# Reordering the scalar engine's per-step work in the context phase (projection evacuation, weight copies, absolute sums)

A Trainium2 kernel in raw Bass, reviewed for correctness before it was run.

## The reference

~~~python
import numpy as np
import jax
import jax.numpy as jnp
def _softmax(x, axis=-1):
    return jax.nn.softmax(x, axis=axis)
def _gelu(x):
    return jax.nn.gelu(x, approximate=True)
def _silu(x):
    return jax.nn.silu(x)
def _sigmoid(x):
    return jax.nn.sigmoid(x)
def _layernorm(x, axis=-1, eps=1e-05):
    m = jnp.mean(x, axis=axis, keepdims=True)
    v = jnp.var(x, axis=axis, keepdims=True)
    return (x - m) / jnp.sqrt(v + eps)
def _scatter_add(tgt, idx, src, axis=0):
    return tgt.at[idx].add(src)
def _segment_sum(src, seg, n):
    return jax.ops.segment_sum(src, seg, n)
kernel_name = 'mk_flamingo_gated_d2_seqx_r4_e5627a'
def setup_inputs(seed: int=0):
    np.random.seed(seed)
    _w = jnp.asarray
    def _rec_inputs():
        import jax
        import jax.numpy as jnp
        _rk = jax.random.key(seed)
        x = -0.000125 + 0.9999 * jax.random.normal(jax.random.fold_in(_rk, 1), (4, 512, 512), jnp.float32)
        _lenS = 512 - jax.random.randint(jax.random.fold_in(_rk, 7), (4,), 0, max(1, 512 // 4) + 1, jnp.int32)
        _lenS2 = 1024 - jax.random.randint(jax.random.fold_in(_rk, 8), (4,), 0, max(1, 1024 // 4) + 1, jnp.int32)
        _ctx_2048P = jax.random.normal(jax.random.fold_in(_rk, 11), (4, 16, 512), jnp.float32)
        _ctx_2048c = jax.random.dirichlet(jax.random.fold_in(_rk, 511), 0.3 * jnp.ones((16,), jnp.float32), (4, 1024))
        _ctx_2048t = jnp.einsum('bsk,bkd->bsd', _ctx_2048c, _ctx_2048P)
        _ctx_2048t = _ctx_2048t * jax.lax.rsqrt(jnp.mean(jnp.square(_ctx_2048t)) + 1e-12) * 0.953939
        ctx_2048 = -0.000514642 + 1.00011 * (_ctx_2048t + 0.3 * jax.random.normal(jax.random.fold_in(_rk, 611), (4, 1024, 512), jnp.float32))
        _validS = jnp.arange(512)[None, :] < _lenS[:, None]
        _validS2 = jnp.arange(1024)[None, :] < _lenS2[:, None]
        _causal = jnp.tril(jnp.ones((512, 512), dtype=bool))
        mask_BxS2_bk0 = jnp.logical_not(jnp.broadcast_to(_validS2[:, :], (4, 1024)))
        _g = jax.random.normal(jax.random.fold_in(_rk, 9001), (2, 2), jnp.float32)
        _g = jnp.sign(_g) * jnp.maximum(jnp.abs(_g), 1.0) + (_g == 0) * 1.0
        g_xattn = _g[0]
        g_ffn = _g[1]
        return (x, ctx_2048, mask_BxS2_bk0, g_xattn, g_ffn)
    x, ctx_2048, mask_BxS2_bk0, g_xattn, g_ffn = _rec_inputs()
    def _L0_xattn_setup():
        import jax, jax.numpy as jnp
        import numpy as np
        key = jax.random.key(seed)
        k1, k2, k3 = jax.random.split(key, 3)
        B, S, D, M = (8, 512, 512, 128)
        hidden_states = jax.random.normal(k1, (B, S, D), dtype=jnp.float32)
        memory_tokens = jax.random.normal(k2, (B, M, D), dtype=jnp.float32)
        memory_mask = jax.random.randint(k3, (B, M), 0, 2).astype(jnp.bool_)
        return {'hidden_states': hidden_states, 'memory_tokens': memory_tokens, 'memory_mask': memory_mask}
    _L0_xattn_all = _L0_xattn_setup()
    _L0_xattn_in = {k: v for k, v in _L0_xattn_all.items() if k in ()}
    del _L0_xattn_all
    def _L0_ffn_setup():
        import jax, jax.numpy as jnp
        import numpy as np
        EPS = 1e-05
        def _weight_quant(w):
            s = 1.0 / jnp.clip(jnp.mean(jnp.abs(w)), EPS, None)
            return jnp.clip(jnp.round(w * s), -1.0, 1.0) / s
        def _act_quant(x):
            s = 127.0 / jnp.clip(jnp.max(jnp.abs(x), axis=-1, keepdims=True), EPS, None)
            return jnp.clip(jnp.round(x * s), -128.0, 127.0) / s
        def bitlinear(x, w):
            wq = w + jax.lax.stop_gradient(_weight_quant(w) - w)
            xq = x + jax.lax.stop_gradient(_act_quant(x) - x)
            return xq @ wq.T
        key = jax.random.key(seed)
        k = jax.random.split(key, 5)
        B, S, H, E, D = (4, 1024, 512, 8, 512)
        x = jax.random.normal(k[0], (B, S, H), dtype=jnp.float32)
        router_w = jax.random.normal(k[1], (E, H), dtype=jnp.float32) * 0.02
        wg = jax.random.normal(k[2], (E, D, H), dtype=jnp.float32) * 0.02
        wu = jax.random.normal(k[3], (E, D, H), dtype=jnp.float32) * 0.02
        wd = jax.random.normal(k[4], (E, H, D), dtype=jnp.float32) * 0.02
        return {'x': x, 'router_w': router_w, 'wg': wg, 'wu': wu, 'wd': wd}
    _L0_ffn_all = _L0_ffn_setup()
    _L0_ffn_in = {k: v for k, v in _L0_ffn_all.items() if k in ('router_w', 'wg', 'wu', 'wd')}
    del _L0_ffn_all
    def _L1_xattn_setup():
        import jax, jax.numpy as jnp
        import numpy as np
        D_MODEL = 512
        NUM_HEADS = 16
        HEAD_DIM = D_MODEL // NUM_HEADS
        key = jax.random.key(seed)
        ks = jax.random.split(key, 10)
        B, S, T = (4, 1024, 256)
        s = 1.0 / np.sqrt(D_MODEL)
        inp = {'query': jax.random.normal(ks[0], (B, S, D_MODEL), jnp.float32), 'key_value': jax.random.normal(ks[1], (B, T, D_MODEL), jnp.float32), 'Wq': jax.random.normal(ks[2], (D_MODEL, D_MODEL), jnp.float32) * s, 'bq': jnp.zeros((D_MODEL,), jnp.float32), 'Wk': jax.random.normal(ks[3], (D_MODEL, D_MODEL), jnp.float32) * s, 'bk': jnp.zeros((D_MODEL,), jnp.float32), 'Wv': jax.random.normal(ks[4], (D_MODEL, D_MODEL), jnp.float32) * s, 'bv': jnp.zeros((D_MODEL,), jnp.float32), 'Wo': jax.random.normal(ks[5], (D_MODEL, D_MODEL), jnp.float32) * s, 'bo': jnp.zeros((D_MODEL,), jnp.float32)}
        return inp
    _L1_xattn_all = _L1_xattn_setup()
    _L1_xattn_in = {k: v for k, v in _L1_xattn_all.items() if k in ('Wq', 'bq', 'Wk', 'bk', 'Wv', 'bv', 'Wo', 'bo')}
    del _L1_xattn_all
    def _L1_ffn_setup():
        import jax, jax.numpy as jnp
        import numpy as np
        E, D_MODEL, D_FF = (8, 512, 2048)
        B, CAP = (4, 256)
        key = jax.random.key(seed)
        k_x, k_w1, k_w2 = jax.random.split(key, 3)
        scale = 0.02
        x = jax.random.normal(k_x, (B, E * CAP, D_MODEL), dtype=jnp.float32)
        w1 = jax.random.normal(k_w1, (E, D_MODEL, D_FF), dtype=jnp.float32) * scale
        b1 = jnp.zeros((E, D_FF), dtype=jnp.float32)
        w2 = jax.random.normal(k_w2, (E, D_FF, D_MODEL), dtype=jnp.float32) * scale
        b2 = jnp.zeros((E, D_MODEL), dtype=jnp.float32)
        return {'x': x, 'w1': w1, 'b1': b1, 'w2': w2, 'b2': b2}
    _L1_ffn_all = _L1_ffn_setup()
    _L1_ffn_in = {k: v for k, v in _L1_ffn_all.items() if k in ('w1', 'b1', 'w2', 'b2')}
    del _L1_ffn_all
    return {'x': x, 'ctx_2048': ctx_2048, 'mask_BxS2_bk0': mask_BxS2_bk0, 'g_xattn': g_xattn, 'g_ffn': g_ffn, 'L0_ffn_router_w': _L0_ffn_in['router_w'], 'L0_ffn_wg': _L0_ffn_in['wg'], 'L0_ffn_wu': _L0_ffn_in['wu'], 'L0_ffn_wd': _L0_ffn_in['wd'], 'L1_xattn_Wq': _L1_xattn_in['Wq'], 'L1_xattn_bq': _L1_xattn_in['bq'], 'L1_xattn_Wk': _L1_xattn_in['Wk'], 'L1_xattn_bk': _L1_xattn_in['bk'], 'L1_xattn_Wv': _L1_xattn_in['Wv'], 'L1_xattn_bv': _L1_xattn_in['bv'], 'L1_xattn_Wo': _L1_xattn_in['Wo'], 'L1_xattn_bo': _L1_xattn_in['bo'], 'L1_ffn_w1': _L1_ffn_in['w1'], 'L1_ffn_b1': _L1_ffn_in['b1'], 'L1_ffn_w2': _L1_ffn_in['w2'], 'L1_ffn_b2': _L1_ffn_in['b2']}
def reference(x, ctx_2048, mask_BxS2_bk0, g_xattn, g_ffn, L0_ffn_router_w, L0_ffn_wg, L0_ffn_wu, L0_ffn_wd, L1_xattn_Wq, L1_xattn_bq, L1_xattn_Wk, L1_xattn_bk, L1_xattn_Wv, L1_xattn_bv, L1_xattn_Wo, L1_xattn_bo, L1_ffn_w1, L1_ffn_b1, L1_ffn_w2, L1_ffn_b2):
    import jax
    import jax.numpy as jnp
    def _L0_xattn_ref(hidden_states, memory_tokens, memory_mask):
        import jax, jax.numpy as jnp
        import numpy as np
        B, S, D = hidden_states.shape
        scale = 1.0 / jnp.sqrt(jnp.asarray(D, hidden_states.dtype))
        scores = jnp.einsum('bsd,bmd->bsm', hidden_states, memory_tokens) * scale
        neg_inf = jnp.asarray(-1e+30, scores.dtype)
        scores = jnp.where(memory_mask[:, None, :], scores, neg_inf)
        attn = jax.nn.softmax(scores, axis=-1)
        readout = jnp.einsum('bsm,bmd->bsd', attn, memory_tokens)
        valid_b = jnp.any(memory_mask, axis=-1)
        out = jnp.where(valid_b[:, None, None], readout, jnp.zeros_like(readout))
        return out
    def _L0_ffn_ref(x, router_w, wg, wu, wd):
        import jax, jax.numpy as jnp
        import numpy as np
        EPS = 1e-05
        def _weight_quant(w):
            s = 1.0 / jnp.clip(jnp.mean(jnp.abs(w)), EPS, None)
            return jnp.clip(jnp.round(w * s), -1.0, 1.0) / s
        def _act_quant(x):
            s = 127.0 / jnp.clip(jnp.max(jnp.abs(x), axis=-1, keepdims=True), EPS, None)
            return jnp.clip(jnp.round(x * s), -128.0, 127.0) / s
        def bitlinear(x, w):
            wq = w + jax.lax.stop_gradient(_weight_quant(w) - w)
            xq = x + jax.lax.stop_gradient(_act_quant(x) - x)
            return xq @ wq.T
        B, S, H = x.shape
        E = wg.shape[0]
        logits = jnp.einsum('bsh,eh->bse', x, router_w)
        idx = jnp.argmax(logits, axis=-1).reshape(-1)
        xf = x.reshape(-1, H)
        out = jnp.zeros_like(xf)
        for e in range(E):
            g = bitlinear(xf, wg[e])
            u = bitlinear(xf, wu[e])
            y = bitlinear(jnp.square(jax.nn.relu(g)) * u, wd[e])
            out = out + jnp.where((idx == e)[:, None], y, 0.0)
        return out.reshape(B, S, H)
    def _L1_xattn_ref(query, key_value, Wq, bq, Wk, bk, Wv, bv, Wo, bo):
        import jax, jax.numpy as jnp
        import numpy as np
        D_MODEL = 512
        NUM_HEADS = 16
        HEAD_DIM = D_MODEL // NUM_HEADS
        B, S, _ = query.shape
        T = key_value.shape[1]
        Q = query @ Wq.T + bq
        K = key_value @ Wk.T + bk
        V = key_value @ Wv.T + bv
        Q = Q.reshape(B, S, NUM_HEADS, HEAD_DIM).transpose(0, 2, 1, 3)
        K = K.reshape(B, T, NUM_HEADS, HEAD_DIM).transpose(0, 2, 1, 3)
        V = V.reshape(B, T, NUM_HEADS, HEAD_DIM).transpose(0, 2, 1, 3)
        scale = 1.0 / np.sqrt(HEAD_DIM).astype(np.float32)
        scores = jnp.einsum('bhsd,bhtd->bhst', Q, K) * scale
        attn = jax.nn.softmax(scores, axis=-1)
        ctx = jnp.einsum('bhst,bhtd->bhsd', attn, V)
        ctx = ctx.transpose(0, 2, 1, 3).reshape(B, S, D_MODEL)
        return ctx @ Wo.T + bo
    def _L1_ffn_ref(x, w1, b1, w2, b2):
        import jax, jax.numpy as jnp
        import numpy as np
        E, D_MODEL, D_FF = (8, 512, 2048)
        B, CAP = (4, 256)
        Bsz, T, d = x.shape
        nE = w1.shape[0]
        cap = T // nE
        xe = x.reshape(Bsz, nE, cap, d)
        h = jnp.einsum('becd,edf->becf', xe, w1) + b1[:, None, :]
        h = jax.nn.gelu(h, approximate=False)
        out = jnp.einsum('becf,efd->becd', h, w2) + b2[:, None, :]
        return out.reshape(Bsz, T, d)
    x = x + jnp.tanh(g_xattn[0]) * _L0_xattn_ref(_layernorm(x, axis=-1), ctx_2048, mask_BxS2_bk0)
    x = x + jnp.tanh(g_ffn[0]) * _L0_ffn_ref(_layernorm(x, axis=-1), L0_ffn_router_w, L0_ffn_wg, L0_ffn_wu, L0_ffn_wd)
    x = x + jnp.tanh(g_xattn[1]) * _L1_xattn_ref(_layernorm(x, axis=-1), ctx_2048, L1_xattn_Wq, L1_xattn_bq, L1_xattn_Wk, L1_xattn_bk, L1_xattn_Wv, L1_xattn_bv, L1_xattn_Wo, L1_xattn_bo)
    x = x + jnp.tanh(g_ffn[1]) * _L1_ffn_ref(_layernorm(x, axis=-1), L1_ffn_w1, L1_ffn_b1, L1_ffn_w2, L1_ffn_b2)
    return x
_drawn_inputs = setup_inputs
def setup_inputs(seed=0):
    import zlib
    import numpy as np
    out = dict(_drawn_inputs(seed))
    spreads = {'g_ffn': (-1.0, 0.6),
     'L1_xattn_bq': (0.0, 2.0),
     'L1_xattn_bk': (0.0, 2.0),
     'L1_xattn_bv': (0.0, 0.8),
     'L1_xattn_bo': (0.0, 2.0),
     'L1_ffn_b1': (0.0, 0.8),
     'L1_ffn_b2': (0.0, 2.0)}
    factors = {'L0_ffn_router_w': 8.0,
     'L0_ffn_wg': 8.0,
     'L0_ffn_wu': 8.0,
     'L0_ffn_wd': 8.0,
     'L1_xattn_Wq': 8.0,
     'L1_xattn_Wk': 8.0,
     'L1_xattn_Wv': 3.311,
     'L1_xattn_Wo': 3.218,
     'L1_ffn_w1': 8.0,
     'L1_ffn_w2': 7.728}
    for name, (base, spread) in spreads.items():
        noise = np.random.default_rng([zlib.crc32(name.encode()), seed]).standard_normal(out[name].shape)
        drawn = base * np.exp(spread * noise) if base else spread * noise
        out[name] = jnp.asarray(drawn.astype(out[name].dtype))
    for name, factor in factors.items():
        out[name] = (out[name] * factor).astype(out[name].dtype)
    return out
~~~

## The kernel before

This version passed the check below.

Parts that the change does not touch are left out, as marked.

~~~python
from contextlib import ExitStack
import concourse.bass as bass
from concourse import mybir
F32 = mybir.dt.float32
BF16 = mybir.dt.bfloat16
ACT = mybir.ActivationFunctionType
ALU = mybir.AluOpType
AX_X = mybir.AxisListType.X
P = 128
B, S, D = 4, 512, 512
T = 1024
KC = D // P
NH, HD = 16, 32
VW = 3 * HD
E = 8
NT = B * S // P
EPS = 1e-5
MAGIC = 1.5 * 2.0 ** 23
DW = D + 8
QD = 4
def three_products(a_hi, a_lo, b_hi, b_lo):
    return ((a_hi, b_hi), (a_hi, b_lo), (a_lo, b_hi))
def context_phase(nc, sem, ctx, wk, bk, wv, keys_dram, values_dram, ident, ctxN, ctxT, x, xres, moments,
                  gate_x, gate_f, gates, weights, wt_dram, means):
    NW = 3 * E
    AFTER_SUM, AFTER_TERN = 2, 5
    w32 = xres[:, 0:3 * QD, :].rearrange("p (s k) d -> p s k d", k=KC)
    tern = xres[:, 3 * QD:, :].rearrange("p k d -> p (k d)").bitcast(BF16).rearrange("p (s k d) -> p s k d", s=2, k=KC)
    scratch = ctxT[:, 0:KC, B * T - D:]
    NQ = B * T // (QD * P)
    ctx_v = ctx.rearrange("b (h u p) d -> (b h) p u d", u=QD, p=P)
    keys_v = keys_dram.rearrange("q r (c p) t -> q c p r t", p=P)
    values_v = values_dram.rearrange("b (h u p) n -> (b h) u p n", u=QD, p=P)
    with ExitStack() as c:
        sb = lambda name, shape, dt: c.enter_context(nc.sbuf_tensor(name, shape, dt))
        rows32 = sb("c_rows32", [P, 2, QD, D], F32)
        wT = sb("c_wT", [P, 2, 2 * KC, D], BF16)
        bias = sb("c_bias", [P, KC], F32)
        kst = sb("c_kst", [P, 2, 2, 512], BF16)
        vst = sb("c_vst", [P, 2, NH, VW], BF16)
        psT = c.enter_context(nc.psum_tensor("c_psT", [P, 2, 2 * KC, P], BF16))
        wout = sb("c_wout", [P, 2, KC, 2 * P], BF16)
        onesf = sb("c_onesf", [P, P], F32)
        absum = sb("c_absum", [P, NW], F32)
        rmean = sb("c_rmean", [P, NW], F32)
        psG = c.enter_context(nc.psum_tensor("c_psG", [P, 4, 512], F32))
        psW = c.enter_context(nc.psum_tensor("c_psW", [P, 2, KC, P], BF16))
        psA = c.enter_context(nc.psum_tensor("c_psA", [P, 512], F32))
        onesf_set = sem("c_onesf_set")
        w_loaded = [sem(f"c_w_loaded{i}") for i in range(3)]
        abs_done, summed, mean_ready, rmean_ready = sem("c_abs_done"), sem("c_summed"), sem("c_mean_ready"), sem("c_rmean_ready")
        scaled, clamped, cast = sem("c_scaled"), sem("c_clamped"), sem("c_cast")
        w_xposed, w_copied = sem("c_w_xposed"), sem("c_w_copied")
        w_stored = [sem(f"c_w_stored{i}") for i in range(2)]
        rows_loaded = [sem(f"c_rows_loaded{i}") for i in range(2)]
        bias_loaded = sem("c_bias_loaded")
        hi_done = sem("c_hi_done")
        lo_done = sem("c_lo_done")
        xposed = sem("c_xposed")
        even_copied = sem("c_even_copied")
        odd_copied = sem("c_odd_copied")
        gemm_done = sem("c_gemm_done")
        hi_out = sem("c_hi_out")
        lo_out = sem("c_lo_out")
        ones_set = sem("c_ones_set")
        ident_zero, ident_ready = sem("c_ident_zero"), sem("c_ident_ready")
        x_loaded = [sem(f"c_x_loaded{i}") for i in range(B)]
        x_stats = sem("c_x_stats")
        x_moments = sem("c_x_moments")
        stats = sb("c_stats", [P, NT, 6], F32)
        gates_loaded, tanh_done = sem("c_gates_loaded"), sem("c_tanh_done")
        raw_gates = sb("c_raw_gates", [P, 4], F32)
        k_stored = [sem(f"c_k_stored{i}") for i in range(2)]
        v_stored = [sem(f"c_v_stored{i}") for i in range(2)]
        def summed_at(s):
            i = (s - AFTER_SUM) // 2
            return i if s % 2 == AFTER_SUM % 2 and 0 <= i < NW else None
        def half_at(s):
            return s - AFTER_TERN if 0 <= s - AFTER_TERN < 2 * NW else None
        with nc.Block() as block:
            @block.gpsimd
            def _(pool):
                nc.gpsimd.memset(ident[:, :], 0.0).then_inc(ident_zero, 1)
                pool.wait_ge(ident_zero, 1)
                nc.gpsimd.affine_select(out=ident[:, :], in_=ident[:, :], compare_op=ALU.not_equal, fill=1.0,
                                        base=0, pattern=[[-1, P]], channel_multiplier=1).then_inc(ident_ready, 1)
                nc.gpsimd.memset(vst[:, :, :, 2 * HD:VW], 1.0).then_inc(ones_set, 1)
                nc.gpsimd.memset(onesf[:, :], 1.0).then_inc(onesf_set, 1)
            @block.sync
            def _(sp):
                def load(j, slot, src):
                    sp.dma_start(rows32[:, slot, :, :], src).then_inc(rows_loaded[slot], 16)
                def store(s):
                    q, n = divmod(s, 8)
                    k = n % QD
                    sp.wait_ge(lo_out, s + 5)
                    if n < QD:
                        sp.dma_start(keys_v[q:q + 1, k].rearrange("o p r t -> p (o r) t"),
                                     kst[:, k % 2, :, :]).then_inc(k_stored[k % 2], 16)
                    else:
                        sp.dma_start(values_v[q:q + 1, k].rearrange("o p n -> p (o n)"),
                                     vst[:, k % 2, :, :].rearrange("p h w -> p (h w)")).then_inc(v_stored[k % 2], 16)
                def load_weights(i):
                    if i >= 3:
                        sp.wait_ge(cast, i - 2)
                    sp.dma_start(w32[:, i % 3, :, :], weights[i % 3][i // 3].rearrange("(u p) d -> p u d", p=P)
                                 ).then_inc(w_loaded[i % 3], 16)
                def store_weights(h):
                    i, r = divmod(h, 2)
                    sp.wait_ge(w_copied, h + 1)
                    sp.dma_start(wt_dram[i // 3, :, i % 3, :, r * 2 * P:(r + 1) * 2 * P],
                                 wout[:, r, :, :]).then_inc(w_stored[r], 16)
                def load_x(b):
                    if b < 3:
                        sp.wait_ge(cast, NW - 2 + b)
                    else:
                        sp.wait_ge(w_xposed, 2 * NW)
                    sp.dma_start(xres[:, 4 * b:4 * b + 4, :],
                                 x[b].rearrange("(u p) d -> p u d", p=P)).then_inc(x_loaded[b], 16)
                def load_ctx(j, slot):
                    sp.wait_ge(lo_done, (j - 1) * QD)
                    load(j, slot, ctx_v[bass.ds(j - 2, 1)].rearrange("o p u d -> p (o u) d"))
                for k in range(2):
                    sp.sem_inc(k_stored[k], 16)
                    sp.sem_inc(v_stored[k], 16)
                load(0, 0, wk.rearrange("(u p) d -> p u d", p=P))
                load(1, 1, wv.rearrange("(u p) d -> p u d", p=P))
                sp.dma_start(bias[:, :], bk.rearrange("(c p) -> p c", p=P),
                             allow_slow_non_contiguous=True).then_inc(bias_loaded, 16)
                for i, g in enumerate((gate_x, gate_f)):
                    sp.dma_start(raw_gates[:, 2 * i:2 * i + 2],
                                 g.rearrange("(o n) -> o n", o=1).to_broadcast([P, 2])).then_inc(gates_loaded, 16)
                load_ctx(2, 0)
                for i in range(3):
                    load_weights(i)
                load_ctx(3, 1)
                load_ctx(4, 0)
                for s in range(8 * NQ):
                    if s % 8 == 0 and s // 8 + 5 < NQ + 2:
                        load_ctx(s // 8 + 5, (s // 8 + 5) % 2)
                    store(s)
                    if (h := half_at(s)) is not None:
                        store_weights(h)
                    if (i := summed_at(s)) is not None and i + 3 < NW:
                        load_weights(i + 3)
                    for b in range(B):
                        if s == 2 * NW + (1, 1, 1, AFTER_TERN)[b]:
                            load_x(b)
                for r in range(2):
                    sp.wait_ge(w_stored[r], 16 * NW)
                for k in range(2):
                    sp.wait_ge(k_stored[k], 16 * (2 * NQ + 1))
                    sp.wait_ge(v_stored[k], 16 * (2 * NQ + 1))
            def split_views(j, par, u):
                t = (j + 6) * QD + u if isinstance(j, int) and j < 2 else (j - 2) * QD + u
                return (ctxN[:, bass.ds(t, 1), 0, :].rearrange("p o d -> p (o d)"),
                        ctxN[:, bass.ds(t, 1), 1, :].rearrange("p o d -> p (o d)"))
            def copy_view(j, u):
                if isinstance(j, int) and j < 2:
                    return wT[:, j, :, u * P:(u + 1) * P]
                return ctxT[:, :, bass.ds(((j - 2) * QD + u) * P, P)]
            @block.scalar
            def _(act):
                def split(j, par):
                    act.wait_ge(rows_loaded[par], (j // 2 + 1) * 16)
                    for u in range(QD):
                        nc.scalar.copy(split_views(j, par, u)[0], rows32[:, par, u, :]).then_inc(hi_done, 1)
                def copy(j):
                    for u in (0, 2):
                        act.wait_ge(xposed, j * QD + u + 1)
                        nc.scalar.copy(copy_view(j, u), psT[:, 0, :, :]).then_inc(even_copied, 1)
                def evacuate(q, n):
                    k = n % QD
                    act.wait_ge(gemm_done, q * 8 + n + 1)
                    if n < QD:
                        act.wait_ge(k_stored[k % 2], q * 32 + k // 2 * 16 + 16)
                        nc.scalar.activation(kst[:, k % 2, 0, :], psG[:, k, :], ACT.Identity,
                                             bias=bias[:, k:k + 1]).then_inc(hi_out, 1)
                    else:
                        act.wait_ge(v_stored[k % 2], q * 32 + k // 2 * 16 + 16)
                        nc.scalar.copy(vst[:, k % 2, :, 0:HD],
                                       psG[:, k, :].rearrange("p (h w) -> p h w", h=NH)).then_inc(hi_out, 1)
                def w_copy(h):
                    act.wait_ge(w_xposed, h + 1)
                    if h >= 2:
                        act.wait_ge(w_stored[h % 2], h // 2 * 16)
                    nc.scalar.copy(wout[:, h % 2, :, :].rearrange("p k (u s) -> p u k s", s=P), psW[:, :, :, :]).then_inc(w_copied, 1)
                def total(i):
                    act.wait_ge(w_loaded[i % 3], i // 3 * 16 + 16)
                    nc.scalar.activation(scratch, w32[:, i % 3, :, :], ACT.Abs,
                                         accum_out=absum[:, i:i + 1]).then_inc(abs_done, 1)
                act.sem_inc(even_copied, 1)
                act.wait_ge(bias_loaded, 16)
                act.wait_ge(ones_set, 1)
                split(0, 0)
                split(1, 1)
                copy(0)
                split(2, 0)
                copy(1)
                split(3, 1)
                copy(2)
                for q in range(NQ):
                    if q + 3 < NQ + 2:
                        if q + 3 == NQ + 1:
                            act.wait_ge(abs_done, NW)
                        copy(q + 3)
                    if q + 4 < NQ + 2:
                        split(q + 4, q % 2)
                    for n in range(8):
                        s = 8 * q + n
                        evacuate(q, n)
                        if (h := half_at(s)) is not None:
                            w_copy(h)
                        if s % 2 == 0 and s // 2 < NW:
                            total(s // 2)
                act.wait_ge(gates_loaded, 32)
                nc.scalar.activation(gates[:, :], raw_gates[:, :], ACT.Tanh).then_inc(tanh_done, 1)
            @block.vector
            def _(dve):
                def split(j, par):
                    for u in range(QD):
                        dve.wait_ge(hi_done, j * QD + u + 1)
                        hi, lo = split_views(j, par, u)
                        nc.vector.tensor_tensor(lo, rows32[:, par, u, :], hi, ALU.subtract).then_inc(lo_done, 1)
                def copy(j):
                    for u in (1, 3):
                        dve.wait_ge(xposed, j * QD + u + 1)
                        nc.vector.tensor_copy(copy_view(j, u), psT[:, 1, :, :]).then_inc(odd_copied, 1)
                def evacuate(q, n):
                    k = n % QD
                    dve.wait_ge(hi_out, q * 8 + n + 1)
                    if n < QD:
                        nc.vector.scalar_tensor_tensor(kst[:, k % 2, 1, :], psG[:, k, :], bias[:, k:k + 1],
                                                       kst[:, k % 2, 0, :], ALU.add, ALU.subtract).then_inc(lo_out, 1)
                    else:
                        nc.vector.tensor_tensor(vst[:, k % 2, :, HD:2 * HD],
                                                psG[:, k, :].rearrange("p (h w) -> p h w", h=NH),
                                                vst[:, k % 2, :, 0:HD], ALU.subtract).then_inc(lo_out, 1)
                def ternary(i):
                    v, m, mean = nc.vector, i % 3, means[:, i // 3, i % 3:i % 3 + 1]
                    dve.wait_ge(summed, i + 1)
                    v.tensor_scalar(mean, psA[:, i:i + 1], 1.0 / (D * D), EPS, ALU.mult, ALU.max).then_inc(mean_ready, 1)
                    dve.wait_ge(mean_ready, i + 1)
                    v.reciprocal(rmean[:, i:i + 1], mean).then_inc(rmean_ready, 1)
                    dve.wait_ge(rmean_ready, i + 1)
                    v.tensor_scalar(w32[:, m, :, :], w32[:, m, :, :], rmean[:, i:i + 1], 1.0, ALU.mult, ALU.min).then_inc(scaled, 1)
                    dve.wait_ge(scaled, i + 1)
                    v.tensor_scalar(w32[:, m, :, :], w32[:, m, :, :], -1.0, MAGIC, ALU.max, ALU.add).then_inc(clamped, 1)
                    dve.wait_ge(clamped, i + 1)
                    if i >= 2:
                        dve.wait_ge(w_xposed, 2 * i - 2)
                    v.tensor_scalar(tern[:, i % 2, :, :], w32[:, m, :, :], -MAGIC, None, ALU.add).then_inc(cast, 1)
                def statistics(t):
                    if t % QD == 0:
                        dve.wait_ge(x_loaded[t // QD], 16)
                    nc.vector.bn_stats(stats[:, t, :], xres[:, t, :]).then_inc(x_stats, 1)
                dve.sem_inc(odd_copied, 1)
                dve.sem_inc(lo_out, 4)
                dve.wait_ge(bias_loaded, 16)
                split(0, 0)
                split(1, 1)
                copy(0)
                split(2, 0)
                copy(1)
                split(3, 1)
                copy(2)
                for q in range(NQ):
                    if q + 3 < NQ + 2:
                        if q + 3 == NQ + 1:
                            dve.wait_ge(abs_done, NW)
                        copy(q + 3)
                    if q + 4 < NQ + 2:
                        split(q + 4, q % 2)
                    for n in range(8):
                        evacuate(q, n)
                        if (i := summed_at(8 * q + n)) is not None:
                            ternary(i)
                        if q == NQ - 1:
                            statistics(2 * n)
                            statistics(2 * n + 1)
                for t in range(NT):
                    dve.wait_ge(x_stats, t + 1)
                    nc.vector.bn_aggr(moments[:, t, :], stats[:, t, :]).then_inc(x_moments, 1)
            @block.tensor
            def _(pe):
                def prepare(j):
                    for u in range(QD):
                        pe.wait_ge(lo_done, j * QD + u + 1)
                        bank_free = even_copied if u % 2 == 0 else odd_copied
                        pe.wait_ge(bank_free, j * 2 + u // 2 + 1)
                        hi, lo = split_views(j, 0, u)
                        for r, half in enumerate((hi, lo)):
                            for k in range(KC):
                                last = nc.tensor.transpose(psT[:, u % 2, r * KC + k, :], half[:, k * P:(k + 1) * P],
                                                           ident[:, :])
                        last.then_inc(xposed, 1)
                def gemm(q, n):
                    if n == 0:
                        pe.wait_ge(even_copied, 2 * q + 7)
                        pe.wait_ge(odd_copied, 2 * q + 7)
                    pe.wait_ge(lo_out, q * 8 + n + 1)
                    k = n % QD
                    for i, (a, b) in enumerate((x + c, y + c) for x, y in ((0, 0), (0, KC), (KC, 0)) for c in range(KC)):
                        if n < QD:
                            last = nc.tensor.matmul(psG[:, k, :], wT[:, 0, a, k * P:(k + 1) * P],
                                                    ctxT[:, b, q * 512:(q + 1) * 512], start=(i == 0), stop=(i == 11))
                        else:
                            last = nc.tensor.matmul(psG[:, k, :], ctxT[:, a, q * 512 + k * P:q * 512 + (k + 1) * P],
                                                    wT[:, 1, b, :], start=(i == 0), stop=(i == 11))
                    last.then_inc(gemm_done, 1)
                def w_total(i):
                    pe.wait_ge(abs_done, i + 1)
                    if i >= 1:
                        pe.wait_ge(mean_ready, i)
                    nc.tensor.matmul(psA[:, i:i + 1], onesf[:, :], absum[:, i:i + 1], start=True, stop=True).then_inc(summed, 1)
                def w_transposes(h):
                    i, r = divmod(h, 2)
                    pe.wait_ge(cast, i + 1)
                    if h >= 1:
                        pe.wait_ge(w_copied, h)
                    for u in range(2):
                        for k in range(KC):
                            last = nc.tensor.transpose(psW[:, u, k, :], tern[:, i % 2, 2 * r + u, k * P:(k + 1) * P], ident[:, :])
                    last.then_inc(w_xposed, 1)
                pe.wait_ge(ident_ready, 1)
                prepare(0)
                prepare(1)
                prepare(2)
                pe.wait_ge(onesf_set, 1)
                for q in range(NQ):
                    if q + 3 < NQ + 2:
                        prepare(q + 3)
                    for n in range(8):
                        s = 8 * q + n
                        if (i := summed_at(s)) is not None:
                            w_total(i)
                        if (h := half_at(s)) is not None:
                            w_transposes(h)
                        gemm(q, n)
def readout_phase(nc, sem, mask, gates, ident, ctxN, ctxT, xres, moments):
    SC = float(D) ** -0.5
    TC = T // P
    with ExitStack() as c:
        sb = lambda name, shape, dt: c.enter_context(nc.sbuf_tensor(name, shape, dt))
        mask8 = sb("a_mask8", [P, B, T], mybir.dt.uint8)
        maskb = sb("a_maskb", [P, B, T], BF16)
        anyb = sb("a_anyb", [P, B], F32)
        factor = sb("a_factor", [P, B], F32)
        half = sb("a_half", [P, NT], F32)
        veps = sb("a_veps", [P, NT], F32)
        rstd = sb("a_rstd", [P, NT], F32)
        xn = sb("a_xn", [P, D], F32)
        xpair = sb("a_xpair", [P, 2, 2, D], BF16)
        xT = sb("a_xT", [P, 2, 2 * KC, P], BF16)
        probs = sb("a_probs", [P, 2, T], F32)
        ppair = sb("a_ppair", [P, 2, 2, T], BF16)
        pT = sb("a_pT", [P, 2, 2 * TC, P], BF16)
        nmax = sb("a_nmax", [P, NT], F32)
        sums = sb("a_sums", [P, NT], F32)
        rsum = sb("a_rsum", [P, NT], F32)
        coef = sb("a_coef", [P, NT], F32)
        stats = sb("a_stats", [P, NT, 6], F32)
        psS = c.enter_context(nc.psum_tensor("a_psS", [P, 2, T], F32))
        psP = c.enter_context(nc.psum_tensor("a_psP", [P, 2, TC, P], BF16))
        psX = c.enter_context(nc.psum_tensor("a_psX", [P, 2 * KC, P], BF16))
        psR = c.enter_context(nc.psum_tensor("a_psR", [P, D], F32))
        mask_loaded = sem("a_mask_loaded")
        setup = sem("a_setup")
        rstd_ready = sem("a_rstd_ready")
        normed = sem("a_normed")
        xhi_done, xlo_done = sem("a_xhi_done"), sem("a_xlo_done")
        xposed = sem("a_xposed")
        xcopied = sem("a_xcopied")
        scored = sem("a_scored")
        masked = sem("a_masked")
        maxed = sem("a_maxed")
        expd = sem("a_expd")
        phi_done, plo_done = sem("a_phi_done"), sem("a_plo_done")
        pposed = sem("a_pposed")
        p_hi_copied = sem("a_p_hi_copied")
        p_lo_copied = sem("a_p_lo_copied")
        readout = sem("a_readout")
        rsum_ready, coef_ready = sem("a_rsum_ready"), sem("a_coef_ready")
        updated = sem("a_updated")
        stats_ready, moments_ready = sem("a_stats_ready"), sem("a_moments_ready")
        with nc.Block() as block:
            @block.sync
            def _(sp):
                sp.dma_start(mask8[:, :, :].rearrange("p b t -> p (b t)"),
                             mask.rearrange("(o b) t -> o (b t)", o=1).to_broadcast([P, B * T])).then_inc(mask_loaded, 16)
            @block.gpsimd
            def _(pool):
                nc.gpsimd.memset(half[:, :], -0.5).then_inc(rstd_ready, 1)
                nc.gpsimd.tensor_scalar(veps[:, :], moments[:, :, 1], EPS, None, ALU.add).then_inc(rstd_ready, 1)
                pool.wait_ge(rstd_ready, 2)
                nc.gpsimd.tensor_tensor(rstd[:, :], veps[:, :], half[:, :], ALU.pow).then_inc(rstd_ready, 1)
            @block.scalar
            def _(act):
                def x_hi(t, par):
                    act.wait_ge(normed, t + 1)
                    act.wait_ge(xposed, t + 1)
                    nc.scalar.copy(xpair[:, par, 0, :], xn[:, :]).then_inc(xhi_done, 1)
                def x_copy(t, par):
                    act.wait_ge(xposed, t + 3)
                    act.wait_ge(scored, t + 1)
                    nc.scalar.copy(xT[:, par, :, :], psX[:, :, :]).then_inc(xcopied, 1)
                def exponentials(t, par):
                    act.wait_ge(maxed, t + 1)
                    nc.scalar.activation(probs[:, par, :], probs[:, par, :], ACT.Exp,
                                         bias=nmax[:, bass.ds(t, 1)], accum_out=sums[:, bass.ds(t, 1)]).then_inc(expd, 1)
                    act.wait_ge(expd, t + 1)
                    act.wait_ge(pposed, t + 1)
                    nc.scalar.copy(ppair[:, par, 0, :], probs[:, par, :]).then_inc(phi_done, 1)
                def p_copy(t, par):
                    act.wait_ge(pposed, t + 3)
                    act.wait_ge(readout, t + 1)
# ... lines 417 to 585 left out
def router_phase(nc, sem, router_w, wt_dram, means, ident, xres, moments, wT, scales, expert_of, place, dispatch_dram):
    NS = NT + E - 1
    with ExitStack() as c:
        sb = lambda name, shape, dt: c.enter_context(nc.sbuf_tensor(name, shape, dt))
# ... lines 590 to 605 left out
        psX = c.enter_context(nc.psum_tensor("r_psX", [P, 2, 2 * KC, P], BF16))
        psR = c.enter_context(nc.psum_tensor("r_psR", [P, 2 * KC, P], BF16))
        psL = c.enter_context(nc.psum_tensor("r_psL", [P, 512], F32))
        logits = psL[:, 0:NT * E].rearrange("p (t e) -> p t e", e=E)
        psC = c.enter_context(nc.psum_tensor("r_psC", [P, 2, 512], F32))
# ... lines 611 to 640 left out
        with nc.Block() as block:
# ... lines 642 to 672 left out
            ROWS_ZERO, RSTD, CONSTS = 1, 4, 15
# ... lines 674 to 715 left out
            def _(dve):
# ... lines 717 to 765 left out
                Z = NT // 2
# ... lines 767 to 775 left out
                H = E // 2
# ... lines 777 to 839 left out
def mixture_phase(nc, sem, ident, wT, scales, expert_of, dispatch_dram, mixture_dram):
    NS = NT + E - 1
    with ExitStack() as c:
        sb = lambda name, shape, dt: c.enter_context(nc.sbuf_tensor(name, shape, dt))
# ... lines 844 to 856 left out
        psG = c.enter_context(nc.psum_tensor("m_psG", [P, 2, 2, D], F32))
        psX = c.enter_context(nc.psum_tensor("m_psX", [P, 2 * KC, P], BF16))
        psH = c.enter_context(nc.psum_tensor("m_psH", [P, 2 * KC, P], BF16))
        psY = c.enter_context(nc.psum_tensor("m_psY", [P, 2, D], F32))
# ... lines 861 to 871 left out
        MAIN = (NS - 3) // 2 * 2
# ... lines 873 to 1035 left out
def gather_phase(nc, sem, place, gates, mixture_dram, xres, moments):
    with ExitStack() as c:
        sb = lambda name, shape, dt: c.enter_context(nc.sbuf_tensor(name, shape, dt))
# ... lines 1039 to 1059 left out
HG = 4
KV_LOADS = 7
# ... lines 1062 to 1071 left out
def query_phase(nc, wq, bq, wo, queries_dram, ident, xres, moments, woT, kst, ones_set, prefetch):
    queries_v = queries_dram.rearrange("b r (c p) s -> b c p r s", p=P)
    NTILE = 2 * QD + NT
    with ExitStack() as c:
        sb = lambda name, shape, dt: c.enter_context(nc.sbuf_tensor(name, shape, dt))
        sem = lambda name: c.enter_context(nc.semaphore(name))
# ... lines 1078 to 1087 left out
        psX = c.enter_context(nc.psum_tensor("q_psX", [P, 2, 2 * KC, P], BF16))
        psG = c.enter_context(nc.psum_tensor("q_psG", [P, 4, 512], F32))
# ... lines 1090 to 1106 left out
        with nc.Block() as block:
# ... lines 1108 to 1129 left out
            def _(act):
# ... lines 1131 to 1138 left out
                def copy(n):
# ... lines 1140 to 1142 left out
                    nc.scalar.copy(target(n), psX[:, 0, :, :]).then_inc(even_copied, 1)
                def evacuate(b):
                    for k in range(KC):
                        act.wait_ge(gemm_done, b * KC + k + 1)
# ... lines 1147 to 1151 left out
                for n in range(NTILE):
# ... lines 1153 to 1155 left out
                    if n >= 4 * QD - 1 and n % QD == 3:
                        evacuate((n - 4 * QD + 1) // QD)
                copy(NTILE - 2)
                evacuate(B - 1)
            @block.vector
            def _(dve):
# ... lines 1162 to 1170 left out
                def copy(n):
# ... lines 1172 to 1174 left out
                    nc.vector.tensor_copy(target(n), psX[:, 1, :, :]).then_inc(odd_copied, 1)
                def evacuate(b):
                    for k in range(KC):
                        dve.wait_ge(hi_out, b * KC + k + 1)
# ... lines 1179 to 1181 left out
                for n in range(NTILE):
# ... lines 1183 to 1191 left out
                    if n >= 4 * QD - 1 and n % QD == 3:
                        evacuate((n - 4 * QD + 1) // QD)
                copy(NTILE - 1)
                evacuate(B - 1)
            @block.tensor
            def _(pe):
# ... lines 1198 to 1224 left out
def attention_phase(nc, queries_dram, keys_dram, values_dram, mixed_dram, ident, kst, vst, kv_loaded, ones_set):
    SC = float(HD) ** -0.5
    KR, AR = 3 * HD, 3 * HD + 3
    G = HG
    TC = T // P
    AHEAD, MAXAHEAD = 4, 7
    RING = 8
    LO_ON_POOL = (0, 2)
    NLD = 3
    q_v = queries_dram.rearrange("b r (g h d) s -> b g r d h s", g=G, h=G)
    mixed_v = mixed_dram.rearrange("b r (h d) s -> b h r d s", h=NH)
    with ExitStack() as c:
        sb = lambda name, shape, dt: c.enter_context(nc.sbuf_tensor(name, shape, dt))
        sem = lambda name: c.enter_context(nc.semaphore(name))
# ... lines 1239 to 1246 left out
        psM = c.enter_context(nc.psum_tensor("t_psM", [P, 2, 2, 512], F32))
        psE = c.enter_context(nc.psum_tensor("t_psE", [P, 2, S], F32))
        psO = c.enter_context(nc.psum_tensor("t_psO", [P, 2, S], F32))
# ... lines 1250 to 1262 left out
        LO_ON_DVE = tuple(u for u in range(4) if u not in LO_ON_POOL)
# ... lines 1264 to 1276 left out
        LAST = B - 1
        EARLY = 4 * MAXAHEAD
        GROUP = 4 * G
        LATE = 5
        SPLIT_AT, TURN_AT = 5, GROUP + LATE + GROUP - EARLY
# ... lines 1282 to 1513 left out
def output_phase(nc, mixed_dram, rsum_dram, bv, bo, ident, xres, woT, x3_dram, gates, xeT, prefetch):
    PER = S // E
# ... lines 1516 to 1519 left out
    with ExitStack() as c:
        sb = lambda name, shape, dt: c.enter_context(nc.sbuf_tensor(name, shape, dt))
        sem = lambda name: c.enter_context(nc.semaphore(name))
# ... lines 1523 to 1534 left out
        psG = c.enter_context(nc.psum_tensor("o_psG", [P, 4, D], F32))
        psX = c.enter_context(nc.psum_tensor("o_psX", [P, 2, 2 * KC, P], BF16))
# ... lines 1537 to 1717 left out
def expert_phase(nc, w1, b1, w2, b2, ident, x3_dram, gates, xeT, piece, w1_loaded, xres, out):
    F = w1.shape[2]
    FC = F // P
    G = FC // 2
    W = 4
    FB = F // W
    PER = S // E
    NTOK = B * PER
# ... lines 1726 to 1729 left out
    with ExitStack() as c:
        sb = lambda name, shape, dt: c.enter_context(nc.sbuf_tensor(name, shape, dt))
        sem = lambda name: c.enter_context(nc.semaphore(name))
# ... lines 1733 to 1743 left out
        psG = c.enter_context(nc.psum_tensor("e_psG", [P, 4, 2, NTOK], F32))
        psO = c.enter_context(nc.psum_tensor("e_psO", [P, 2, D], F32))
        psB = c.enter_context(nc.psum_tensor("e_psB", [P, P], F32))
# ... lines 1747 to 1944 left out
def flamingo_kernel(nc, a, out):
    dram = lambda name, shape, dt: nc.dram_tensor(name, shape, dt, kind="Internal").ap()
# ... lines 1947 to 1956 left out
    def sem(name):
        used.append(nc.alloc_semaphore(name))
        return used[-1]
    with ExitStack() as c:
        ident = c.enter_context(nc.sbuf_tensor("ident", [P, P], BF16))
        xres = c.enter_context(nc.sbuf_tensor("xres", [P, NT, D], F32))
        moments = c.enter_context(nc.sbuf_tensor("moments", [P, NT, 2], F32))
        gates = c.enter_context(nc.sbuf_tensor("gates", [P, 4], F32))
        means = c.enter_context(nc.sbuf_tensor("means", [P, E, 3], F32))
        with ExitStack() as early:
            ctxN = early.enter_context(nc.sbuf_tensor("ctxN", [P, B * T // P, 2, D], BF16))
            ctxT = early.enter_context(nc.sbuf_tensor("ctxT", [P, 2 * KC, B * T], BF16))
# ... lines 1969 to 1972 left out
        with ExitStack() as moe:
            wT = moe.enter_context(nc.sbuf_tensor("wT", [P, E, 3, KC, D], BF16))
            scales = moe.enter_context(nc.sbuf_tensor("scales", [P, 2, NT + E - 1], F32))
            expert_of = moe.enter_context(nc.sbuf_tensor("expert_of", [P, NT + E - 1], mybir.dt.int32))
            place = moe.enter_context(nc.sbuf_tensor("place", [P, NT], mybir.dt.int32))
# ... lines 1978 to 1983 left out
        with ExitStack() as late:
            woT = late.enter_context(nc.sbuf_tensor("woT", [P, 2 * KC, D], BF16))
            with ExitStack() as slots:
                kst = slots.enter_context(nc.sbuf_tensor("kst", [3 * HD + 3, HG, HG, T], BF16))
                vst = slots.enter_context(nc.sbuf_tensor("vst", [P, HG, T // P, HG, VW], BF16))
                ones_set = slots.enter_context(nc.semaphore("ones_set"))
                kv_loaded = [slots.enter_context(nc.semaphore(f"kv_loaded{i}")) for i in range(HG)]
# ... lines 1991 to 1996 left out
            xeT = late.enter_context(nc.sbuf_tensor("xeT", [P, 2 * KC, E, B * S // E], BF16))
            F = a["L1_ffn_w1"].shape[2]
            piece = late.enter_context(nc.sbuf_tensor("piece", [P, KC, F], F32))
            piece_loaded = [late.enter_context(nc.semaphore(f"piece_loaded{i}")) for i in range(KC)]
# ... lines 2001 to 2009 left out
_INS = ['x', 'ctx_2048', 'mask_BxS2_bk0', 'g_xattn', 'g_ffn', 'L0_ffn_router_w', 'L0_ffn_wg', 'L0_ffn_wu',
        'L0_ffn_wd', 'L1_xattn_Wq', 'L1_xattn_bq', 'L1_xattn_Wk', 'L1_xattn_bk', 'L1_xattn_Wv', 'L1_xattn_bv',
        'L1_xattn_Wo', 'L1_xattn_bo', 'L1_ffn_w1', 'L1_ffn_b1', 'L1_ffn_w2', 'L1_ffn_b2']
def kernel(**inputs):
# ... lines 2014 to 2019 left out
    for name in _INS:
        a = np.ascontiguousarray(inputs[name])
        arrays["in_" + name] = a
        aps[name] = nc.dram_tensor("in_" + name, a.shape, my.dt.from_np(a.dtype), kind="ExternalInput").ap()
    out = nc.dram_tensor("out_0", (4, 512, 512), my.dt.float32, kind="ExternalOutput").ap()
# ... lines 2025 to 2028 left out
~~~

## The change

In each of the 64 steps of the context phase, the tensor engine issues its expert-weight work first and the key/value matmuls after it. The change puts the scalar engine's work in the same order: the copy of transposed ternary weights, then the absolute sum of the next weight matrix, then the evacuation of the step's projection. The aim is to free the weight-transpose bank sooner and to do the weight work while the matmuls still run, instead of standing idle on `gemm_done`.

~~~diff
--- before.py
+++ after.py
@@ -207,13 +207,13 @@
                     if q + 4 < NQ + 2:
                         split(q + 4, q % 2)
                     for n in range(8):
                         s = 8 * q + n
-                        evacuate(q, n)
                         if (h := half_at(s)) is not None:
                             w_copy(h)
                         if s % 2 == 0 and s // 2 < NW:
                             total(s // 2)
+                        evacuate(q, n)
                 act.wait_ge(gates_loaded, 32)
                 nc.scalar.activation(gates[:, :], raw_gates[:, :], ACT.Tanh).then_inc(tanh_done, 1)
             @block.vector
             def _(dve):
~~~

## The check

The check is the build for the chip, then a run in the instruction-level simulator with its race detector on. The run must end, and the outputs must be finite and agree with the reference within bounds. The ways it can end:

A. it passes
B. a data race: two accesses to the same memory (SBUF, PSUM or DRAM) that nothing orders, a PSUM bank conflict among them
C. a semaphore race: a wait that different increments can meet, or an increment or clear that is not ordered with a wait and can change what the wait sees
D. deadlock or hang: instructions wait on each other for ever, whether the build finds the cycle, the simulator stops, or the run times out
E. NaN or inf turns up in an output or on the way
F. wrong values: finite, but they differ from the reference by more than the check allows
G. a read of memory that was never written or still holds another tile's data, or an access out of bounds
H. the build refuses the kernel: no space, an operand or instruction that the hardware rules do not allow, or a check of the builder such as low-precision accumulation
I. the chip stops the program with an error

## The review, before the run

Only the ACT stream of `context_phase` changes. Counts, shapes, addresses and operands stay the same. The questions are whether the new order closes a wait cycle, and whether an ordering that came through `evacuate` is lost.

**Deadlock.**
- At step s, `w_copy(h)` has h = s-5. It waits for `w_xposed`, which PE posts at step s ahead of `gemm(s)`.
- Those transposes need `cast` from DVE step s-3 or s-4, and `w_copied >= h` from ACT step s-1.
- `w_stored` needs SP step s-2, which needs DVE evacuation s-2.
- `total(i)` at step 2i needs `load_weights(i)`. SP issues it at step 2i-4, after `cast >= i-2` from DVE step 2i-4.
- `gemm(s)` needs `lo_out >= s+1`. With the four initial counts, that is evacuation s-4.
- Nothing that ACT now does before `evacuate(s)` depends on `evacuate(s)`, so there is no cycle. The `prepare`/`copy`/`split` handshake at each q boundary is unchanged.

**Buffers with direct guards, safe.**
- psW: PE waits `w_copied`, ACT waits `w_xposed`.
- wout: `w_stored[h % 2] >= h // 2 * 16`, with one store in flight per semaphore.
- w32: DVE rewrites a slot only after `summed`, which follows `abs_done`. The reload waits for `cast`.
- psG: ACT waits `gemm_done`, DVE waits `hi_out`, and PE reuses a bank after `lo_out`.
- kst and vst: the `k_stored`/`v_stored` thresholds are untouched.
- psA: the next column is written after `mean_ready`.
- PSUM use is 2+4+1+1 = 8 banks, with no new pair of engines on a bank.
- `load_x` over w32 and tern still waits for `cast` or for `w_xposed >= 48`.

**scratch, the doubtful place.** Every `total(i)` writes its unwanted elementwise result to one region, `scratch = ctxT[:, 0:KC, B * T - D:]`. No wait inside `total` covers the previous write there.

Before the change the order came indirectly. PE at step 2i+2 runs `w_total(i)`, which has `pe.wait_ge(abs_done, i + 1)`, and then `gemm`. ACT's `evacuate(2i+2)` waited for that gemm before `total(i+1)` was issued.

Now `total(i+1)` precedes that evacuation:
- Step 6 onwards: `w_copy(s-5)` waits for transposes that PE issues after `w_total((s-2)/2)`. For s = 6, `w_xposed >= 2` implies `abs_done >= 3`. These steps are still ordered.
- Step 2: `half_at(2)` is None. Between `total(0)` and `total(1)` ACT waits only for `gemm_done >= 1` and `>= 2`, the pre-incremented `k_stored`, and `w_loaded[1] >= 16`. PE waits for `abs_done >= 1` only at its step 2, after gemms 0 and 1. No path orders the two writes.
- Step 4: `half_at(4)` is None too. `evacuate(2)` proves only `abs_done >= 1`, and gemm 3 adds nothing about `total(1)`. `k_stored[1] >= 32` in `evacuate(3)` reaches back only to evacuation 1, before `total(1)`. So `total(1)` and `total(2)` are unordered.

Both writes are on ACT, so the verdict depends on whether the detector accepts program order for a same-engine write after write. The code suggests that it does not. Before `copy(q + 3)` at `q + 3 == NQ + 1`, ACT waits on its own semaphore: `act.wait_ge(abs_done, NW)`. On ACT that wait serves only to separate ACT's scratch writes from ACT's own copy into the same columns. The VectorE page of the Trainium skill also says that queue order is not a data-visibility fence between consecutive instructions, though it measures reads after writes.

**Values.** scratch is never read as data before `copy(9)` overwrites it, and `absum` has a column per matrix. If the detector accepts the pair, the numbers are unchanged. There is no new uninitialised read or illegal operand.

Least trust: `total(1)` and `total(2)` writing scratch at steps 2 and 4, before `w_copy` begins to supply an order.

Chances: A 0.27, B 0.66, C 0.02, D 0.03, E 0.003, F 0.007, G 0.005, H 0.003, I 0.002.

Forecast: B

## The result

The version failed with a data race.

~~~text
RaceCondition: Single-core race (core 0)
WRITE(ctxT) without proper synchronization with prior op WRITE(ctxT) which is Activation instruction #29, but this WRITE is only synchronized with Activation instructions through #23.
Prior Instruction I-416 : ACT Activation wait:S[c_w_loaded0]>=16 out=[dt.bfloat16@ctxT_set+3584:[[32768, 128], [4096, 4], [1, 512]], dt.float32@c_absum_set:[[24, 128], [1, 1]]] in=[dt.float32@xres_set:[[8192, 128], [1, 2048]], 0, 1, 0] func=ActivationFunctionType.Abs  update:S[c_abs_done]++1
Current Instruction I-424 : ACT Activation wait:S[c_w_loaded1]>=16 out=[dt.bfloat16@ctxT_set+3584:[[32768, 128], [4096, 4], [1, 512]], dt.float32@c_absum_set+1:[[24, 128], [1, 1]]] in=[dt.float32@xres_set+2048:[[8192, 128], [1, 2048]], 0, 1, 0] func=ActivationFunctionType.Abs  update:S[c_abs_done]++1
~~~

## The repair

A later version passed the same check. Against the failing version:

~~~diff
--- before.py
+++ after.py
@@ -181,18 +181,20 @@
                         nc.scalar.copy(vst[:, k % 2, :, 0:HD],
                                        psG[:, k, :].rearrange("p (h w) -> p h w", h=NH)).then_inc(hi_out, 1)
                 def w_copy(h):
                     act.wait_ge(w_xposed, h + 1)
                     if h >= 2:
                         act.wait_ge(w_stored[h % 2], h // 2 * 16)
                     nc.scalar.copy(wout[:, h % 2, :, :].rearrange("p k (u s) -> p u k s", s=P), psW[:, :, :, :]).then_inc(w_copied, 1)
                 def total(i):
                     act.wait_ge(w_loaded[i % 3], i // 3 * 16 + 16)
+                    if i >= 1:
+                        act.wait_ge(abs_done, i)
                     nc.scalar.activation(scratch, w32[:, i % 3, :, :], ACT.Abs,
                                          accum_out=absum[:, i:i + 1]).then_inc(abs_done, 1)
                 act.sem_inc(even_copied, 1)
                 act.wait_ge(bias_loaded, 16)
                 act.wait_ge(ones_set, 1)
                 split(0, 0)
                 split(1, 1)
                 copy(0)
                 split(2, 0)
~~~

## Why

**The fault.** The reorder in ACT's step loop moved `evacuate(q, n)` behind `total(s // 2)`. For `total(1)` and `total(2)` that took away the only path that ordered them after the previous write to one scratch region. Every `total(i)` writes its elementwise output to `scratch = ctxT[:, 0:KC, B * T - D:]`. Its only wait is on `w_loaded[i % 3]`, which concerns the input.

The message names this pair:
- Both outputs are `ctxT_set+3584` with the same pattern.
- I-416 accumulates into column 0 and waits on `c_w_loaded0`, so it is `total(0)`.
- I-424 accumulates into column 1, reads `xres_set+2048` and waits on `c_w_loaded1`, so it is `total(1)`.

**The order before the change.** At step 2, PE runs `w_total(0)`, with `pe.wait_ge(abs_done, i + 1)`, ahead of `gemm`. ACT's `evacuate` of step 2 waited for `gemm_done >= 3` before `total(1)` was issued. So `total(1)` followed `abs_done >= 1`.

**The numbers in the message.** ACT's compute instructions, counted from 1, are:
- `split(0)` 1–4, `split(1)` 5–8, `copy(0)` 9–10, `split(2)` 11–14
- `copy(1)` 15–16, `split(3)` 17–20, `copy(2)` 21–22
- in trip q = 0: `copy(3)` 23–24, `split(4)` 25–28

At step 0 `half_at(0)` is None, so `total(0)` is 29. The evacuations of steps 0 and 1 are 30 and 31, and `total(1)` is 32.

Before `total(1)`, the latest ACT work that the waits prove finished comes through `gemm_done >= 2`. Those gemms follow `prepare(3)` on PE. Its u = 2 trip waits for `even_copied >= 3*2 + 1 + 1 = 8`. One count is the initial `sem_inc`, so seven copies are proven, and the seventh is instruction 23. On `lo_out`, gemms 0 and 1 need `>= 1` and `>= 2`, which the four initial counts meet, and gemm 0's `even_copied >= 7` proves one copy fewer. `k_stored[0]` and `k_stored[1]` are also met by their initial increments. This agrees with "instruction #29" and "only synchronized with Activation instructions through #23".

By the code, `total(2)` at step 4 is unordered against `total(1)` in the same way. The run ended on the earlier pair, so this one is not confirmed by it. From step 6, `w_copy(2i-5)` waits for transposes that PE issues after `w_total(i-1)`, so later trips were ordered.

**The repair.** It adds `if i >= 1:` and `act.wait_ge(abs_done, i)` to `total`. Only `total` increments `abs_done`, once per trip, so the wait means that totals 0 to i-1 have completed. This gives every scratch write a direct order after all earlier ones, whatever the step order. The increments awaited come from earlier instructions of the same stream, so no cycle arises.

It is a cure: a real completion wait on the hazard itself. Nothing else is changed, and the new step order stays.

**Not settled.** Whether the reorder gains time is not shown.

## On a chip

Probably only the checker objects here: by the code, nothing reads `scratch` as data before `copy(9)` overwrites it, and both engines wait for `abs_done >= NW` before that copy, so it does not matter which write lands last. The Trainium skill's page on VectorE warns that same-engine order without a semaphore can leave stale reads, but it gives no measurement of two such ScalarE writes. No chip run is shown.

## The review in hindsight

The forecast was right, and for the cause that the tool reported. The deciding step was to ask what ACT has waited for when `total(1)` is issued at step 2: "`half_at(2)` is None", gemms 0 and 1 precede PE's `abs_done` wait, and `k_stored` is met by its initial increments.

It left one question open, whether the detector accepts program order for two writes on one engine. It answered that from the existing `act.wait_ge(abs_done, NW)`, ACT's wait on its own semaphore, and the run bore that out.

It also placed the boundary correctly by the code: steps 2 and 4 exposed, step 6 onwards ordered through `w_copy`. The run confirms only step 2. No real flaw is visible. Carrying the count one step further, to seven proven copies, would have given the checker's #23.

## What to carry to other kernels

When instructions are moved within one engine's stream, list for each moved pair which completion the old position implied through another engine, and recheck the first trips, where optional work is still absent and initial semaphore counts satisfy waits. A throwaway output that every trip writes to the same bytes is still a write the detector tracks, even when both writes are on one engine. Order it with a direct wait on the previous writer's semaphore, so that it does not depend on where other work stands in the loop.
